# A change to a kernel

A Trainium2 kernel in raw Bass. Each change is traced through the code before it is run; then its result is given, and at the end why.

## The inputs

The reference program's inputs, by name, type and shape:

~~~text
x: float32 [64, 128, 128]
ctx_1024: float32 [64, 120, 128]
L0_xattn_Wq: float32 [128, 128]
L0_xattn_bq: float32 [128]
L0_xattn_Wk: float32 [128, 128]
L0_xattn_bk: float32 [128]
L0_xattn_Wv: float32 [128, 128]
L0_xattn_bv: float32 [128]
L0_ffn_router_w: float32 [8, 128]
L0_ffn_actor_w1: float32 [50, 128]
L0_ffn_actor_b1: float32 [50]
L0_ffn_actor_w2: float32 [6, 50]
L0_ffn_actor_b2: float32 [6]
L0_ffn_gate_w: float32 [8, 336, 128]
L0_ffn_up_w: float32 [8, 336, 128]
L0_ffn_down_w: float32 [8, 128, 336]
~~~

## The kernel

This version passes the check below. Parts that the changes do not touch are left out, as marked.

~~~python
from contextlib import ExitStack
import numpy as np
import concourse.bass as bass
from concourse import mybir
F32 = mybir.dt.float32
F16 = mybir.dt.float16
U32 = mybir.dt.uint32
ALU = mybir.AluOpType
ACT = mybir.ActivationFunctionType
AX = mybir.AxisListType
P = 128
BATCHES, CTX = 64, 120
BB = 4
NT = BB * P
NC = BB * CTX
BLOCKS = BATCHES // BB
EXPERTS, HIDDEN = 8, 336
ROWS = P // EXPERTS
TILES = HIDDEN // ROWS
ALL = BLOCKS * TILES
ACTOR, KMAX = 50, 6
# ... lines 22 to 24 left out
TINY = 2.0 ** -126
TANH_TOP = 30.0
# ... lines 27 to 33 stand in the diff
S_SCALE = 256.0
PART = TILES // 3
# ... lines 36 to 40 left out
def program(nc, x, ctx_t, consts, consts16, gate_t, up_t, down_t, out):
    x_blocks = x.rearrange("(t b p) d -> t p b d", b=BB, p=P)
    out_blocks = out.rearrange("(t b p) d -> t p b d", b=BB, p=P)
    ctx_blocks = ctx_t.rearrange("p (t n) -> t p n", n=NC)
    with ExitStack() as stack:
        def sb(name, shape, dt=F32):
            return stack.enter_context(nc.sbuf_tensor(name, shape, dt))
        def sem(name):
            return stack.enter_context(nc.semaphore(name))
        bank = [stack.enter_context(nc.psum_tensor(f"bank{k}", [P, 512], F32)) for k in range(8)]
        gate_bank, up_bank, y_bank, x0, x1 = bank[0:2], bank[2:5], bank[5], bank[6], bank[7]
# ... lines 52 to 58 left out
        wq_sb, wk_sb, wv_t, ar_t = (const(n) for n in (P, P, P, HALF))
        bq_col, bk_col, b1_col, is_actor = (const(1) for _ in range(4))
        logits_sb = const(2 * LOGITS)
        bv_sb, iota_sb = const(P), const(KMAX)
# ... lines 63 to 68 left out
        key_t, key_col = sb("key_t", [P, P]), sb("key_col", [P, 1])
# ... lines 70 to 77 left out
        raw = [sb(f"raw_{n}", [P, TILES * P]) for n in ("gate", "up", "down")]
        w_hi = [sb(f"{n}_hi", [P, TILES * P], F16) for n in ("gate", "up", "down")]
        w_lo = [sb(f"{n}_lo", [P, TILES * P], F16) for n in ("gate", "up", "down")]
# ... lines 81 to 90 left out
        x_in = [sb(f"x_in{k}", [P, BB, P]) for k in range(2)]
        ctx_in = [sb(f"ctx_in{k}", [P, NC]) for k in range(2)]
        x2_all = sb("x2_all", [P, BLOCKS, BB, P])
        stats1, stats2 = sb("stats1", [P, BB, 6]), sb("stats2", [P, BB, 6])
        mv1, mv2 = sb("mv1", [P, BB, 2]), sb("mv2", [P, BB, 2])
        ve1, ve2 = sb("ve1", [P, BB]), sb("ve2", [P, BB])
        less1, less2 = sb("less1", [P, BB]), sb("less2", [P, BB])
        rstd1, rstd2 = sb("rstd1", [P, BB]), sb("rstd2", [P, BB])
        shift1, shift2 = sb("shift1", [P, BB]), sb("shift2", [P, BB])
        xn_nat, xn2_nat = sb("xn_nat", [P, BB, P]), sb("xn2_nat", [P, BB, P])
# ... lines 101 to 106 stand in the diff
        sums, inv_sum = sb("sums", [P, BB]), sb("inv_sum", [P, BB])
        probs_t = sb("probs_t", [CTX, BB * P])
# ... lines 109 to 141 left out
        out_sb = [sb(f"out_sb{k}", [P, BB, P]) for k in range(2)]
        consts_in, consts16_in = sem("consts_in"), sem("consts16_in")
        weights_in = [sem(f"weights_in{n}") for n in range(9)]
        x_loaded = [sem(f"x_loaded{k}") for k in range(2)]
        ctx_loaded = [sem(f"ctx_loaded{k}") for k in range(2)]
        setup_act, setup_pool, setup_dve = sem("setup_act"), sem("setup_pool"), sem("setup_dve")
        w_stat, w_sum_ready, w_max_ready, w_turned, w_top_ready, w_spread, w_chain, w_mul_ready, y_scale_ready = (
            sem(n) for n in ("w_stat", "w_sum_ready", "w_max_ready", "w_turned", "w_top_ready", "w_spread", "w_chain",
                             "w_mul_ready", "y_scale_ready"))
        w_hi_done, w_lo_done, warm_ready = sem("w_hi_done"), sem("w_lo_done"), sem("warm_ready")
        ln1_stats, ln1_mv, ln1_ve, ln1_less, ln1_rstd, ln1_shift, xn_ready = (
            sem(n) for n in ("ln1_stats", "ln1_mv", "ln1_ve", "ln1_less", "ln1_rstd", "ln1_shift", "xn_ready"))
# ... lines 154 to 159 stand in the diff
        ln2_stats, ln2_mv, ln2_ve, ln2_less, ln2_rstd, ln2_shift, xn2_ready, t2_done, xn2t_ready = (
            sem(n) for n in ("ln2_stats", "ln2_mv", "ln2_ve", "ln2_less", "ln2_rstd", "ln2_shift", "xn2_ready",
                             "t2_done", "xn2t_ready"))
        hi_ready, lo_ready = sem("hi_ready"), sem("lo_ready")
        ar_top_ready, ar_hi_ready, ar_ready = sem("ar_top_ready"), sem("ar_hi_ready"), sem("ar_ready")
        halves_in = [sem(f"halves_in{k}") for k in range(2)]
        ah_done, a_ready, sq_ready, arg_ready, tanh_ready, gelu_ready, al_done, al_ready = (
            sem(n) for n in ("ah_done", "a_ready", "sq_ready", "arg_ready", "tanh_ready", "gelu_ready", "al_done",
                             "al_ready"))
        rmax_ready, rless_ready, rexp_ready, psum_ready, pinv_ready, prob_ready, apart_ready, ahead_ready = (
            sem(n) for n in ("rmax_ready", "rless_ready", "rexp_ready", "psum_ready", "pinv_ready",
# ... lines 171 to 178 left out
        gate_done, up_done, silu_ready, weighted_ready, hid_ready, hid_hi_ready, hid_lo_ready, down_done = (
            sem(n) for n in ("gate_done", "up_done", "silu_ready", "weighted_ready", "hid_ready", "hid_hi_ready",
                             "hid_lo_ready", "down_done"))
        y_ready, yt_done, out_ready = sem("y_ready"), sem("yt_done"), sem("out_ready")
        stored = [sem(f"stored{k}") for k in range(2)]
        def wait(eng, s, value):
            if not isinstance(value, int) or value > 0:
                eng.wait_ge(s, value)
        def is_block(n):
            return not isinstance(n, int) or 0 <= n < BLOCKS
        def is_tile(n):
# ... lines 190 to 195 stand in the diff
            k, c = WEIGHT_PARTS[n]
            return k, slice(c * PART * P, (c + 1) * PART * P)
        def turns(eng, turn):
            for t in range(LOOP_FIRST):
                turn(t, t % 2)
            with eng.Fori(LOOP_FIRST // 2, LOOP_END // 2) as i:
# ... lines 202 to 207 left out
        def _(sp):
# ... lines 209 to 211 left out
            def load_ctx(n, par):
                wait(sp, vp_done, n - 1)
                sp.dma_start(ctx_in[par][:], ctx_blocks[n]).then_inc(ctx_loaded[par], 16)
            def load_weights(k, w):
                for c in range(3):
                    cols = slice(c * PART * P, (c + 1) * PART * P)
                    sp.dma_start(raw[k][:, cols], w[:, cols]).then_inc(weights_in[3 * k + c], 16)
# ... lines 219 to 222 left out
            load_weights(0, gate_t)
            load_weights(1, up_t)
# ... lines 225 to 230 stand in the diff
            def turn(t, par):
                by_dma = is_block(t + 1) and not by_tensor(t + 1)
                if by_dma:
                    sp.wait_ge(hi_ready, t + 2)
                elif is_block(t - 2):
                    sp.wait_ge(out_ready, t - 1)
                if is_block(t - 2):
                    sp.dma_start(out_blocks[t - 2], out_sb[par][:]).then_inc(stored[par], 16)
                if by_dma:
                    turned(xn_hi[1 - par], xn2_hi).then_inc(halves_in[1 - par], 16)
                    sp.wait_ge(lo_ready, t + 2)
                if is_block(t + 3) and not (isinstance(t, int) and t == 0):
                    sp.dma_start(x_in[1 - par][:], x_blocks[t + 3]).then_inc(x_loaded[1 - par], 16)
                if by_dma:
# ... lines 245 to 251 stand in the diff
                    turned(unit_lo, spread_lo).then_inc(units_in, 16)
            turns(sp, turn)
            sp.wait_ge(out_ready, BLOCKS)
            sp.dma_start(out_blocks[BLOCKS - 1], out_sb[1][:]).then_inc(stored[1], 16)
            for par in range(2):
                sp.wait_ge(stored[par], 16 * (BLOCKS // 2))
        @block.tensor
        def _(pe):
            mm, transpose = nc.tensor.matmul, nc.tensor.transpose
            def turn_x(n, dst=x0):
                pe.wait_ge(xn_ready, n + 1)
                if dst is x0:
                    wait(pe, x2_ready, n)
                    if isinstance(n, int) and n == 2:
                        pe.wait_ge(bc_ready, 1)
                for b in range(BB):
                    last = transpose(dst[:, b * P:(b + 1) * P], xn_nat[:, b, :], ident_sb)
                last.then_inc(t1_done, 1)
            def key_weights():
                pe.wait_ge(wq_chain, 3)
                mm(gate_bank[0][:, 0:P], wk_sb, wq_even[:], start=True, stop=True)
                mm(gate_bank[0][:, P:P + 1], wq_even[:], bk_col, start=True, stop=True).then_inc(key_done, 1)
# ... lines 274 to 301 stand in the diff
                last.then_inc(st_done, 1)
            def score_broadcast(n):
                pe.wait_ge(st_ready, n + 1)
# ... lines 305 to 312 stand in the diff
            def actor_router(n):
                pe.wait_ge(xn2t_ready, n + 1)
                for odd in range(2):
                    tokens = xn2_t[:].rearrange("p (h s n) -> p s h n", h=2, s=2)[:, odd]
                    last = mm(x1[odd * HALF:(odd + 1) * HALF, 0:2 * P].rearrange("p (h n) -> p h n", h=2), ar_t, tokens,
                              start=True, stop=True)
                last.then_inc(ah_done, 1)
            def actor_router_split(n, par):
# ... lines 321 to 326 stand in the diff
                                           (ar_hi, xn_hi, False, True)):
                    for odd in range(2):
                        tokens = x[par][:].rearrange("p (h s n) -> p s h n", h=2, s=2)[:, odd]
                        last = mm(x1[odd * HALF:(odd + 1) * HALF, 0:2 * P].rearrange("p (h n) -> p h n", h=2), w[:],
                                  tokens, start=first, stop=final)
                last.then_inc(ah_done, 1)
            def probs_transposes(n, dst=x1):
                pe.wait_ge(exp_done, n + 1)
                if dst is x1:
# ... lines 336 to 341 stand in the diff
            def logits(n):
                pe.wait_ge(gelu_ready, n + 1)
                for h in range(2):
                    last = mm(x1[:, 2 * h * LOGITS:2 * (h + 1) * LOGITS], a_gelu2[:, h * P:(h + 1) * P], logits_sb,
                              start=True, stop=True)
                last.then_inc(al_done, 1)
            def result_transposes(n):
                pe.wait_ge(y_ready, n + 1)
                wait(pe, ptt_ready, upto(n + 3))
                wait(pe, al_ready, upto(n + 2))
                for b in range(BB):
# ... lines 353 to 366 stand in the diff
                mm(dst, w_lo[w][:, cols], hi, start=False, stop=False)
                return mm(dst, w_hi[w][:, cols], hi, start=False, stop=stop)
            def weights_turned(i, lo, hi):
                pe.wait_ge(w_max_ready, i + 1)
# ... lines 371 to 377 stand in the diff
                mm((gate_bank[0], y_bank)[i][:, P:P + hi - lo], w_top[0:hi - lo, i * P:(i + 1) * P],
                   consts_sb[0:hi - lo, 0:hi - lo], start=True, stop=True).then_inc(w_spread, 1)
            def gate(t, par, j):
# ... lines 381 to 386 stand in the diff
                elif j == 0:
                    pe.wait_ge(halves_in[par], 16 * (t - par))
                if isinstance(t, int) and t == 0 and j % PART == 0:
                    pe.wait_ge(w_lo_done, PARTS_BEFORE[0][j // PART])
                wait(pe, silu_ready, n - G_BANKS + 1)
                split_product(gate_bank[(par + j) % G_BANKS][:], 0, j, xn_hi[par][:], xn_lo[par][:], True, True)\
                    .then_inc(gate_done, 1)
            def up(t, par, j):
# ... lines 395 to 404 stand in the diff
            def down(t, par, j):
                n = TILES * t + j
                if isinstance(t, int) and t == 0 and j % PART == 0:
                    pe.wait_ge(w_lo_done, PARTS_BEFORE[2][j // PART])
                pe.wait_ge(hid_lo_ready, n + 1)
                if isinstance(t, int) and t == 0 and j == 0:
# ... lines 411 to 413 left out
                split_product(y_bank[:], 2, j, hid_hi[j % HRING][:], hid_lo[j % HRING][:], j == 0, j == TILES - 1)\
                    .then_inc(down_done, 1)
            def turn(t, par):
                nxt = 1 - par
                for j in range(TILES):
                    if isinstance(t, int) and t == 0 and j == 2:
# ... lines 420 to 426 stand in the diff
                    elif j == 5 and is_block(t + 1):
                        actor_router_split(t + 1, nxt)
                    if j == 4 and is_block(t + 2):
                        turn_x(t + 2)
                    if j == 7 and is_block(t + 2):
# ... lines 432 to 438 stand in the diff
                    if j == 14 and is_block(t + 2):
# ... lines 440 to 453 stand in the diff
                            if j == max(FIRST_DOWN + k // 2, k + LAG):
                                down(t, par, k)
                    elif is_tile(TILES * t + j - LAG):
# ... lines 457 to 461 left out
            for _ in range(WARM):
                mm(gate_bank[1][:], xn_hi[1][:, 0:P], xn_hi[1][:], start=True, stop=True)
            pe.wait_ge(consts_in, 16)
# ... lines 465 to 491 stand in the diff
            af = nc.scalar.activation
            def weight_high(n):
                k, cols = weight_part(n)
                act.wait_ge(w_mul_ready, 1 if k < 2 else 2)
                af(w_hi[k][:, cols], raw[k][:, cols], ACT.Copy, scale=w_mul[:, k:k + 1]).then_inc(w_hi_done, 1)
# ... lines 497 to 502 left out
            def norm1(n, par, lo, hi):
                act.wait_ge(ln1_shift, n + 1)
                wait(act, t1_done, n)
                for b in range(lo, hi):
                    last = af(xn_nat[:, b, :], x_in[par][:, b, :], ACT.Identity, bias=shift1[:, b:b + 1],
                              scale=rstd1[:, b:b + 1])
                if hi == BB:
                    last.then_inc(xn_ready, 1)
            def norm2(n, lo, hi):
                act.wait_ge(ln2_shift, n + 1)
                if isinstance(n, int) and n == 2:
                    act.wait_ge(t2_done, 2)
                else:
                    act.wait_ge(lo_ready, n)
                for b in range(lo, hi):
                    last = af(xn2_nat[:, b, :], x2_all[:, n, b, :], ACT.Identity, bias=shift2[:, b:b + 1],
                              scale=rstd2[:, b:b + 1])
                if hi == BB:
                    last.then_inc(xn2_ready, 1)
# ... lines 522 to 525 left out
            def turned_x2(n):
# ... lines 527 to 529 left out
                af(xn2_t[:], x1[:], ACT.Copy).then_inc(xn2t_ready, 1)
            def x2_high(n, par):
                act.wait_ge(xn2t_ready, n + 1)
                wait(act, up_done, TILES * (n - 1))
                af(xn_hi[par][:], xn2_t[:], ACT.Copy).then_inc(hi_ready, 1)
            def token_high(n):
                act.wait_ge(xn2_ready, n + 1)
                af(xn2_hi[:], xn2_nat[:].rearrange("p b d -> p (b d)"), ACT.Copy).then_inc(hi_ready, 1)
            def actor_high():
                act.wait_ge(w_mul_ready, 2)
# ... lines 540 to 547 stand in the diff
                if isinstance(n, int) and n == 2:
                    act.wait_ge(ar_ready, 1)
                af(a_sb[:], x1[:, 0:2 * P], ACT.Identity, bias=b1_col,
                   scale=1.0 if by_tensor(n) else ar_scale[:]).then_inc(a_ready, 1)
            def square(n):
                act.wait_ge(a_ready, n + 1)
                af(x1[:, 0:2 * P], x1[:, 0:2 * P], ACT.Square, bias=b1_root[:],
                   scale=sq_scale[:] if by_tensor(n) else ar_root[:]).then_inc(sq_ready, 1)
# ... lines 556 to 559 left out
            def exps(n):
                act.wait_ge(below_ready, n + 1)
                wait(act, pt_done, n)
                wait(act, sum_ready, n)
                af(probs[:].rearrange("p b n -> p (b n)"), below[:], ACT.Exp).then_inc(exp_done, 1)
# ... lines 565 to 568 left out
            def turned_probs(n, src=x1):
                act.wait_ge(pt_done, n + 1)
                wait(act, o_done, n)
                af(probs_t[:], src[0:CTX, :], ACT.Copy).then_inc(ptt_ready, 1)
            def score_copy(n):
                act.wait_ge(st_done, n + 1)
                wait(act, bc_done, n)
                af(score_t[:], x0[0:2 * EXPERTS, :].bitcast(F16)[:, 0:NT], ACT.Copy).then_inc(st_ready, 1)
            def score_spread(n, par):
                act.wait_ge(bc_done, n + 1)
                wait(act, weighted_ready, TILES * (n - 1))
                af(score_bc[par][:], x0[:], ACT.Copy).then_inc(bc_ready, 1)
# ... lines 581 to 597 left out
            def gated(t, par, j):
                n = TILES * t + j
                act.wait_ge(gate_done, n + 1)
                wait(act, weighted_ready, n - RING + 1)
                af(silu[j % RING][:], gate_bank[(par + j) % G_BANKS][:], ACT.Silu, scale=silu_scale[:])\
                    .then_inc(silu_ready, 1)
            def turn(t, par):
                nxt = 1 - par
                for j in range(TILES):
                    if j == 3 and is_block(t - 1):
                        result_copy(t - 1)
                    if is_tile(TILES * t + j - 1):
                        if j >= 1:
# ... lines 611 to 624 stand in the diff
                        square(t + 1)
                    if j == 5 and is_block(t + 2):
# ... lines 627 to 629 left out
                    if j == 9 and (is_block(t + 1) or is_block(t + 2)):
                        nc.scalar.preload_act_table(ACT.Exp)
                        if is_block(t + 1):
                            router_exps(t + 1)
                        if is_block(t + 2):
                            exps(t + 2)
                        nc.scalar.preload_act_table(ACT.Silu)
                    if j == 12 and is_block(t + 2):
                        turned_probs(t + 2)
                    if j == 13 and is_block(t + 3):
                        norm1(t + 3, nxt, 0, 2)
                    if j == 14 and is_block(t + 3):
# ... lines 642 to 648 stand in the diff
                    if j == 20 and is_block(t + 2):
                        norm2(t + 2, 2, BB)
                    if j == 0 and is_block(t + 1) and not by_tensor(t + 1):
# ... lines 652 to 659 stand in the diff
            act.dma_start(consts16_sb[:], consts16).then_inc(consts16_in, 16)
            act.wait_ge(consts_in, 16)
            nc.scalar.preload_act_table(ACT.Exp)
            act.wait_ge(key_done, 1)
            af(key_t[:], gate_bank[0][:, 0:P], ACT.Copy, scale=SCALE).then_inc(key_ready, 1)
            af(key_col[:], gate_bank[0][:, P:P + 1], ACT.Copy, scale=SCALE).then_inc(key_ready, 1)
            act.wait_ge(key_ready, 2)
            act.wait_ge(setup_dve, 4)
# ... lines 668 to 699 stand in the diff
        def _(pool):
# ... lines 701 to 713 left out
            def rstd_1(n):
                pool.wait_ge(ln1_mv, n + 1)
                wait(pool, xn_ready, n)
                g.tensor_tensor(ve1[:], mv1[:, :, 1], eps_sb[:], ALU.add).then_inc(ln1_ve, 1)
                g.tensor_tensor(less1[:], mv1[:, :, 0], neg_one[:], ALU.mult).then_inc(ln1_less, 1)
                pool.wait_ge(ln1_ve, n + 1)
                g.tensor_tensor(rstd1[:], ve1[:], neg_half[:], ALU.pow).then_inc(ln1_rstd, 1)
                pool.wait_ge(ln1_rstd, n + 1)
                pool.wait_ge(ln1_less, n + 1)
                g.tensor_tensor(shift1[:], less1[:], rstd1[:], ALU.mult).then_inc(ln1_shift, 1)
            def rstd_2(n):
                pool.wait_ge(ln2_mv, n + 1)
                wait(pool, xn2_ready, n)
                g.tensor_tensor(ve2[:], mv2[:, :, 1], eps_sb[:], ALU.add).then_inc(ln2_ve, 1)
                g.tensor_tensor(less2[:], mv2[:, :, 0], neg_one[:], ALU.mult).then_inc(ln2_less, 1)
                pool.wait_ge(ln2_ve, n + 1)
                g.tensor_tensor(rstd2[:], ve2[:], neg_half[:], ALU.pow).then_inc(ln2_rstd, 1)
# ... lines 731 to 736 stand in the diff
            def token_low(n):
                pool.wait_ge(hi_ready, n + 1)
                g.tensor_tensor(xn2_lo[:], xn2_nat[:].rearrange("p b d -> p (b d)"), xn2_hi[:], ALU.subtract)\
                    .then_inc(lo_ready, 1)
            def route_probs(n):
                pool.wait_ge(pinv_ready, n + 1)
                wait(pool, score_ready, n)
                g.tensor_tensor(prob[:], route_exp[:], over(p_inv[:], EXPERTS), ALU.mult).then_inc(prob_ready, 1)
# ... lines 745 to 794 left out
            def turn(t, par):
                nxt = 1 - par
                for j in range(TILES):
                    if is_tile(TILES * t + j + 1):
# ... lines 799 to 802 left out
                    if j == 6 and is_block(t + 3):
# ... lines 804 to 811 stand in the diff
                    if j == 12 and is_block(t + 1):
# ... lines 813 to 819 left out
                    if j == 17 and is_block(t + 2):
# ... lines 821 to 835 stand in the diff
        def _(dve):
# ... lines 837 to 842 left out
            def weight_tops(i, lo, hi):
                dve.wait_ge(w_stat, 3)
                dve.wait_ge(w_sum_ready, 3 * i + 3)
                if i == 1:
                    dve.wait_ge(ar_top_ready, 1)
                v.tensor_reduce(w_max[:, lo:hi], w_abs[:, lo:hi, :], AX.X, ALU.max).then_inc(w_max_ready, 1)
# ... lines 849 to 883 left out
            def weight_low(n):
                k, cols = weight_part(n)
                dve.wait_ge(w_hi_done, n + 1)
                v.scalar_tensor_tensor(w_lo[k][:, cols], raw[k][:, cols], w_mul[:, k:k + 1], w_hi[k][:, cols],
                                       ALU.mult, ALU.subtract).then_inc(w_lo_done, 1)
            def stats_1(n, par):
                dve.wait_ge(x_loaded[par], 8 * (n - par) + 16)
                wait(dve, ln1_mv, n)
                for b in range(BB):
                    last = v.bn_stats(stats1[:, b, :], x_in[par][:, b, :])
# ... lines 894 to 897 left out
            def aggregate_1(n):
                for b in range(BB):
                    last = v.bn_aggr(mv1[:, b, :], stats1[:, b, :])
                last.then_inc(ln1_mv, 1)
            def stats_2_waits(n):
                dve.wait_ge(x2_ready, n + 1)
                wait(dve, ln2_mv, n)
            def stats_2(n):
                for b in range(BB):
                    last = v.bn_stats(stats2[:, b, :], x2_all[:, n, b, :])
                last.then_inc(ln2_stats, 1)
            def aggregate_2_waits(n):
                dve.wait_ge(ln2_stats, n + 1)
                wait(dve, ln2_shift, n)
            def aggregate_2(n):
                for b in range(BB):
                    last = v.bn_aggr(mv2[:, b, :], stats2[:, b, :])
                last.then_inc(ln2_mv, 1)
            def norm1(n, par):
                dve.wait_ge(ln1_rstd, n + 1)
                wait(dve, t1_done, n)
                for b in range(BB):
                    last = v.tensor_scalar(xn_nat[:, b, :], x_in[par][:, b, :], mv1[:, b, 0:1], rstd1[:, b:b + 1],
                                           ALU.subtract, ALU.mult)
                last.then_inc(xn_ready, 1)
            def norm2(n):
                dve.wait_ge(ln2_rstd, n + 1)
                wait(dve, t2_done, n)
                for b in range(BB):
                    last = v.tensor_scalar(xn2_nat[:, b, :], x2_all[:, n, b, :], mv2[:, b, 0:1], rstd2[:, b:b + 1],
                                           ALU.subtract, ALU.mult)
                last.then_inc(xn2_ready, 1)
            def row_max(n, src=x0):
                dve.wait_ge(e_done, n + 1)
                wait(dve, below_ready, n)
                v.tensor_reduce(row_top[:], src[:, 0:NC].rearrange("p (b n) -> p b n", b=BB), AX.X, ALU.max)\
                    .then_inc(top_ready, 1)
            def row_below(n, src=x0):
                dve.wait_ge(top_ready, n + 1)
                wait(dve, exp_done, n)
                v.tensor_tensor(below[:].rearrange("p (b n) -> p b n", b=BB),
                                src[:, 0:NC].rearrange("p (b n) -> p b n", b=BB),
                                row_top[:].unsqueeze(2).broadcast_to([P, BB, CTX]), ALU.subtract)\
                    .then_inc(below_ready, 1)
            def row_sum(n):
                dve.wait_ge(exp_done, n + 1)
                wait(dve, inv_ready, n)
                v.tensor_reduce(sums[:], probs[:], AX.X, ALU.add).then_inc(sum_ready, 1)
                dve.wait_ge(sum_ready, n + 1)
                wait(dve, x2_ready, n)
                v.reciprocal(inv_sum[:], sums[:]).then_inc(inv_ready, 1)
            def values(n, src=x0):
                dve.wait_ge(vp_done, n + 1)
                wait(dve, o_done, n)
                v.tensor_tensor(v_sb[:].rearrange("p (b d) -> p b d", b=BB),
                                src[0:CTX, :].rearrange("p (b d) -> p b d", b=BB),
                                bv_sb[0:CTX, :].unsqueeze(1).broadcast_to([CTX, BB, P]), ALU.add).then_inc(v_ready, 1)
            def residual(n, par, lo, hi, src=x0):
                dve.wait_ge(o_done, n + 1)
                dve.wait_ge(inv_ready, n + 1)
                for b in range(lo, hi):
                    last = v.scalar_tensor_tensor(x2_all[:, n, b, :], src[:, b * P:(b + 1) * P], inv_sum[:, b:b + 1],
                                                  x_in[par][:, b, :], ALU.mult, ALU.add)
                if hi == BB:
                    last.then_inc(x2_ready, 1)
# ... lines 963 to 1039 left out
            def turn(t, par):
                nxt = 1 - par
                for j in range(TILES):
# ... lines 1043 to 1048 left out
                    if j == 7 and is_block(t + 2):
                        row_max(t + 2)
                    if j == 8 and is_block(t + 2):
                        row_below(t + 2)
                    if j == 8 and is_block(t + 1):
                        router_less(t + 1)
                        actor_logits(t + 1)
                    if j == 10 and is_block(t + 1):
# ... lines 1057 to 1063 stand in the diff
                    if j == 13 and is_block(t + 1):
                        route_rank(t + 1)
                        count_first(t + 1)
                    if j == 14 and is_block(t + 2):
                        residual(t + 2, par, 0, 2)
# ... lines 1069 to 1128 left out
            row_max(0)
            row_below(0)
            values(0, up_bank[2])
            row_sum(0)
            weight_magnitude(1)
            residual(0, 0, 0, BB)
            stats_2_waits(0)
            stats_2(0)
# ... lines 1137 to 1172 stand in the diff
           L0_ffn_gate_w, L0_ffn_up_w, L0_ffn_down_w):
    import concourse.bacc as bacc
# ... lines 1175 to 1223 left out
~~~

## The check

Each version is built for the chip and then run in the instruction-level simulator with its race detector on. The run must end, and the outputs must be finite and agree with the reference within bounds. A version can fail by a data race, a semaphore race, a deadlock, NaN or inf, wrong values, a read of memory that it has not written, or a refusal by the build. The simulator fills memory that was never written with NaN and refuses most reads of bytes that still belong to an earlier tile.

## Change 1, to the kernel above

~~~diff
--- before.py
+++ after.py
@@ -27,7 +27,9 @@
 LEAD, LAG = 2, 3
 LOOP_FIRST, LOOP_END, LAST_TURN = 4, 12, BLOCKS
 G_BANKS, U_BANKS, RING, HRING = 2, 3, 3, 7
-WARM = 9
+WARM = 14
+EARLY = range(2, 6)
+EARLY_GATES, EARLY_UPS, EARLY_SILUS = 5, 3, 3
 HALF, LOGITS = 64, KMAX + EXPERTS
 W_TOP = (2.0 ** 8, 2.0 ** 15, 2.0 ** 15, 2.0 ** 8)
 H_SCALE = 2.0 ** -7
@@ -101,6 +103,8 @@
         xn_t, xn2_t = sb("xn_t", [P, NT]), sb("xn2_t", [P, NT])
         k_t = sb("k_t", [P, NC])
         v_sb = sb("v_sb", [CTX, BB * P])
+        k_early = {n: sb(f"k_early{n}", [P, NC]) for n in EARLY}
+        v_early = {n: sb(f"v_early{n}", [CTX, BB * P]) for n in (1, *EARLY)}
         row_top = sb("row_top", [P, BB])
         below = sb("below", [P, NC])
         probs = sb("probs", [P, BB, CTX])
@@ -154,6 +158,8 @@
         wq_chain, key_done, key_ready = sem("wq_chain"), sem("key_done"), sem("key_ready")
         t1_done, xnt_ready, kp_done, kt_ready, vp_done, v_ready = (
             sem(n) for n in ("t1_done", "xnt_ready", "kp_done", "kt_ready", "vp_done", "v_ready"))
+        v_raw_ready, v_early_ready = sem("v_raw_ready"), sem("v_early_ready")
+        ctx_early_in = {n: sem(f"ctx_early_in{n}") for n in EARLY[2:]}
         e_done, top_ready, below_ready, exp_done, sum_ready, inv_ready, pt_done, ptt_ready, o_done, x2_ready = (
             sem(n) for n in ("e_done", "top_ready", "below_ready", "exp_done", "sum_ready", "inv_ready", "pt_done",
                              "ptt_ready", "o_done", "x2_ready"))
@@ -190,6 +196,23 @@
             return not isinstance(n, int) or 0 <= n < ALL
         def upto(n):
             return min(n + 1, BLOCKS) if isinstance(n, int) else n + 1
+        def begun(t, j, early):
+            return isinstance(t, int) and t == 0 and j < early
+        def is_early(n):
+            return isinstance(n, int) and n in EARLY
+        def keys_of(n):
+            return k_early[n] if is_early(n) else k_t
+        def values_of(n):
+            return v_early[n] if isinstance(n, int) and n in v_early else v_sb
+        def ctx_of(n, par):
+            return out_sb[par][:].rearrange("p b d -> p (b d)")[:, 0:NC] if is_early(n) and n in ctx_early_in else ctx_in[par][:]
+        def wait_ctx(eng, n, par):
+            if is_early(n) and n in ctx_early_in:
+                eng.wait_ge(ctx_early_in[n], 16)
+            else:
+                eng.wait_ge(ctx_loaded[par], 8 * (n - par) + (16 if isinstance(n, int) and n < 4 else 0))
+        def values_made(n):
+            return n + 1 if isinstance(n, int) and n == 0 else n - 4
         def by_tensor(n):
             return isinstance(n, int) and n < 2
         def weight_part(n):
@@ -225,6 +248,9 @@
             load_weights(2, down_t)
             for n in range(2, 4):
                 load_ctx(n, n % 2)
+            for n in ctx_early_in:
+                sp.dma_start(ctx_of(n, n % 2), ctx_blocks[n]).then_inc(ctx_early_in[n], 16)
+            for n in range(2, 4):
                 load_x(n, n % 2)
             def turned(dst, src):
                 return sp.dma_start(dst[:].rearrange("p (b n) -> p b n", b=BB), src[:], transpose=True)
@@ -245,7 +271,7 @@
                     turned(xn_lo[1 - par], xn2_lo).then_inc(halves_in[1 - par], 16)
                 if is_block(t + 1):
                     sp.wait_ge(spread_lo_ready, t + 1)
-                if is_block(t + 4):
+                if is_block(t + 4) and not is_early(t + 4):
                     sp.dma_start(ctx_in[par][:], ctx_blocks[t + 4]).then_inc(ctx_loaded[par], 16)
                 if is_block(t + 1):
                     turned(unit_hi, spread_hi).then_inc(units_in, 16)
@@ -274,28 +300,33 @@
             def energies(n, dst=x0):
                 pe.wait_ge(xnt_ready, n + 1)
                 pe.wait_ge(kt_ready, n + 1)
+                if isinstance(n, int) and n == 1:
+                    pe.wait_ge(x2_ready, 1)
                 for b in range(BB):
                     last = mm(dst[:, b * CTX:(b + 1) * CTX], xn_t[:, b * P:(b + 1) * P],
-                              k_t[:, b * CTX:(b + 1) * CTX], start=True, stop=True)
+                              keys_of(n)[:, b * CTX:(b + 1) * CTX], start=True, stop=True)
                 last.then_inc(e_done, 1)
             def values(n, par, dst=x0):
-                pe.wait_ge(ctx_loaded[par], 8 * (n - par) + 16)
+                wait_ctx(pe, n, par)
                 if dst is x0:
                     pe.wait_ge(below_ready, n + 1)
                 for b in range(BB):
-                    last = mm(dst[0:CTX, b * P:(b + 1) * P], ctx_in[par][:, b * CTX:(b + 1) * CTX], wv_t,
+                    last = mm(dst[0:CTX, b * P:(b + 1) * P], ctx_of(n, par)[:, b * CTX:(b + 1) * CTX], wv_t,
                               start=True, stop=True)
                 last.then_inc(vp_done, 1)
             def attend(n, dst=x0):
                 pe.wait_ge(ptt_ready, n + 1)
-                pe.wait_ge(v_ready, n + 1)
-                for b in range(BB):
-                    last = mm(dst[:, b * P:(b + 1) * P], probs_t[:, b * P:(b + 1) * P], v_sb[:, b * P:(b + 1) * P],
-                              start=True, stop=True)
+                if isinstance(n, int) and n in v_early:
+                    pe.wait_ge(v_early_ready, n)
+                else:
+                    pe.wait_ge(v_ready, values_made(n))
+                for b in range(BB):
+                    last = mm(dst[:, b * P:(b + 1) * P], probs_t[:, b * P:(b + 1) * P],
+                              values_of(n)[:, b * P:(b + 1) * P], start=True, stop=True)
                 last.then_inc(o_done, 1)
             def score_transposes(n):
                 pe.wait_ge(s16_ready, n + 1)
-                wait(pe, x2_ready, upto(n + 1))
+                pe.wait_ge(below_ready, 2)
                 for b in range(BB):
                     last = transpose(x0[0:2 * EXPERTS, :].bitcast(F16)[:, b * P:(b + 1) * P], score16[:, b, :],
                                      ident16_sb)
@@ -305,8 +336,10 @@
                 mm(x0[:], sel_sb, score_t[:], start=True, stop=True).then_inc(bc_done, 1)
             def turn_x2(n):
                 pe.wait_ge(xn2_ready, n + 1)
-                wait(pe, kt_ready, upto(n + 1))
-                wait(pe, out_ready, n - 2)
+                if n == 0:
+                    pe.wait_ge(ptt_ready, 1)
+                else:
+                    pe.wait_ge(al_ready, 1)
                 for b in range(BB):
                     last = transpose(x1[:, b * P:(b + 1) * P], xn2_nat[:, b, :], ident_sb)
                 last.then_inc(t2_done, 1)
@@ -321,6 +354,7 @@
                 pe.wait_ge(halves_in[par], 16 * (n - par))
                 if isinstance(n, int) and n == 2:
                     pe.wait_ge(ar_ready, 1)
+                    pe.wait_ge(ptt_ready, 3)
                 wait(pe, kt_ready, upto(n + 1))
                 wait(pe, out_ready, n - 2)
                 for w, x, first, final in ((ar_hi, xn_lo, True, False), (ar_lo, xn_hi, False, False),
@@ -336,6 +370,8 @@
                     wait(pe, al_ready, upto(n - 1))
                 if isinstance(n, int) and n < 2:
                     pe.wait_ge(kt_ready, n + 1)
+                if isinstance(n, int) and n == 1:
+                    pe.wait_ge(v_raw_ready, 3)
                 for b in range(BB):
                     last = transpose(dst[0:CTX, b * P:(b + 1) * P], probs[:, b, :], ident_sb)
                 last.then_inc(pt_done, 1)
@@ -353,14 +389,14 @@
                     last = transpose(x1[:, b * P:(b + 1) * P], y_sb[:, b * P:(b + 1) * P], ident_sb)
                 last.then_inc(yt_done, 1)
             def keys(n, par, dst=x1):
-                pe.wait_ge(ctx_loaded[par], 8 * (n - par) + 16)
+                wait_ctx(pe, n, par)
                 if dst is x1:
                     wait(pe, out_ready, n - 3)
                     wait(pe, ptt_ready, n)
                     wait(pe, al_ready, n - 1)
                 if isinstance(n, int) and n == 0:
                     pe.wait_ge(key_ready, 2)
-                mm(dst[:, 0:NC], key_t[:], ctx_in[par][:], start=True, stop=True).then_inc(kp_done, 1)
+                mm(dst[:, 0:NC], key_t[:], ctx_of(n, par), start=True, stop=True).then_inc(kp_done, 1)
             def split_product(dst, w, tile, hi, lo, start, stop):
                 cols = slice(tile * P, (tile + 1) * P)
                 mm(dst, w_hi[w][:, cols], lo, start=start, stop=False)
@@ -371,7 +407,7 @@
                 if i == 0:
                     pe.wait_ge(key_ready, 2)
                 else:
-                    pe.wait_ge(v_ready, 2)
+                    pe.wait_ge(x2_ready, 2)
                 transpose((gate_bank[0], y_bank)[i][0:hi - lo, 0:P], w_max[:, lo:hi], ident_sb).then_inc(w_turned, 1)
             def weights_spread(i, lo, hi):
                 pe.wait_ge(w_top_ready, 2 * i + 2)
@@ -381,6 +417,8 @@
                 n = TILES * t + j
                 if isinstance(t, int) and t == 0 and j == 0:
                     pe.wait_ge(w_mul_ready, 1)
+                if isinstance(t, int) and t == 0 and j == 1:
+                    pe.wait_ge(kt_ready, 5)
                 if j == 0 and by_tensor(t):
                     pe.wait_ge(hi_ready, t + 1)
                     pe.wait_ge(lo_ready, t + 1)
@@ -395,10 +433,9 @@
                 n = TILES * t + j
                 if isinstance(t, int) and t == 0 and j % PART == 0:
                     pe.wait_ge(w_lo_done, PARTS_BEFORE[1][j // PART])
-                if isinstance(t, int) and t == 0 and j < U_BANKS:
-                    pe.wait_ge(x2_ready, 2)
+                if isinstance(t, int) and t == 0 and j == 0:
+                    pe.wait_ge(kt_ready, 6)
                     pe.wait_ge(ptt_ready, 2)
-                    pe.wait_ge(v_ready, 2)
                 wait(pe, hid_lo_ready, n - U_BANKS + 1)
                 split_product(up_bank[j % U_BANKS][:], 1, j, xn_hi[par][:], xn_lo[par][:], True, True)\
                     .then_inc(up_done, 1)
@@ -420,7 +457,7 @@
                         weights_turned(1, 2, 4)
                     if isinstance(t, int) and t == 0 and j == 4:
                         weights_spread(1, 2, 4)
-                    if j == 1 and by_tensor(t + 1):
+                    if j == 3 and by_tensor(t + 1):
                         turn_x2(t + 1)
                     if j == 5 and by_tensor(t + 1):
                         actor_router(t + 1)
@@ -432,7 +469,7 @@
                         energies(t + 2)
                     if j == 8 and is_block(t + 1):
                         logits(t + 1)
-                    if j == 10 and is_block(t + 2):
+                    if j == 10 and is_block(t + 2) and not is_early(t + 2):
                         values(t + 2, par)
                     if j == 12 and is_block(t + 2):
                         probs_transposes(t + 2)
@@ -440,14 +477,14 @@
                         attend(t + 2)
                     if j == 15 and is_block(t - 1):
                         result_transposes(t - 1)
-                    if j == 18 and is_block(t + 3):
+                    if j == 18 and is_block(t + 3) and not is_early(t + 3):
                         keys(t + 3, nxt)
-                    if is_tile(TILES * t + j + LEAD):
+                    if is_tile(TILES * t + j + LEAD) and not begun(t, j + LEAD, EARLY_GATES):
                         if j + LEAD < TILES:
                             gate(t, par, j + LEAD)
                         else:
                             gate(t + 1, nxt, j + LEAD - TILES)
-                    if is_tile(TILES * t + j):
+                    if is_tile(TILES * t + j) and not begun(t, j, EARLY_UPS):
                         up(t, par, j)
                     if isinstance(t, int) and t == 0:
                         for k in range(TILES):
@@ -465,27 +502,47 @@
             pe.wait_ge(consts16_in, 16)
             key_weights()
             keys(0, 0)
+            turn_x(0)
+            keys(1, 1, up_bank[1])
+            energies(0)
             values(0, 0, up_bank[2])
-            keys(1, 1, up_bank[1])
-            turn_x(0)
-            energies(0)
             values(1, 1, y_bank)
             probs_transposes(0)
             turn_x(1, up_bank[0])
             attend(0)
-            energies(1, up_bank[0])
+            energies(1)
+            keys(2, 0, gate_bank[1])
+            pe.wait_ge(v_ready, 1)
+            values(2, 0, up_bank[2])
+            weights_turned(0, 0, 2)
+            pe.wait_ge(xnt_ready, 2)
+            keys(3, 1, up_bank[0])
             turn_x2(0)
-            weights_turned(0, 0, 2)
-            probs_transposes(1, up_bank[1])
             weights_spread(0, 0, 2)
             actor_router(0)
-            attend(1, up_bank[0])
+            values(3, 1, up_bank[1])
+            pe.wait_ge(kt_ready, 3)
+            keys(4, 0, gate_bank[1])
+            pe.wait_ge(v_raw_ready, 2)
+            values(4, 0, up_bank[2])
             logits(0)
+            pe.wait_ge(kt_ready, 4)
+            keys(5, 1, up_bank[0])
             gate(0, 0, 0)
+            probs_transposes(1, up_bank[1])
             gate(0, 0, 1)
+            pe.wait_ge(v_raw_ready, 1)
+            values(5, 1, y_bank)
+            gate(0, 0, 2)
+            up(0, 0, 0)
             score_transposes(0)
+            pe.wait_ge(v_raw_ready, 5)
+            attend(1, y_bank)
             score_broadcast(0)
-            keys(2, 0)
+            gate(0, 0, 3)
+            up(0, 0, 1)
+            up(0, 0, 2)
+            gate(0, 0, 4)
             turns(pe, turn)
         @block.scalar
         def _(act):
@@ -540,8 +597,12 @@
                 af(ar_hi[:], ar_t, ACT.Copy, scale=w_mul[:, 3:4]).then_inc(ar_hi_ready, 1)
             def keys(n, src=x1):
                 act.wait_ge(kp_done, n + 1)
-                wait(act, e_done, n)
-                af(k_t[:], src[:, 0:NC], ACT.Identity, bias=key_col[:]).then_inc(kt_ready, 1)
+                if not is_early(n):
+                    wait(act, e_done, n)
+                af(keys_of(n)[:], src[:, 0:NC], ACT.Identity, bias=key_col[:]).then_inc(kt_ready, 1)
+            def values(n, src):
+                act.wait_ge(vp_done, n + 1)
+                af(v_early[n][:], src[0:CTX, :], ACT.Copy).then_inc(v_raw_ready, 1)
             def actor(n):
                 act.wait_ge(ah_done, n + 1)
                 wait(act, gelu_ready, n)
@@ -611,14 +672,13 @@
                             high(t, j - 1)
                         else:
                             high(t - 1, TILES - 1)
-                    if is_tile(TILES * t + j + LEAD):
+                    if is_tile(TILES * t + j + LEAD) and not begun(t, j + LEAD, EARLY_SILUS):
                         if j + LEAD < TILES:
                             gated(t, par, j + LEAD)
                         else:
                             gated(t + 1, nxt, j + LEAD - TILES)
-                    if j == 1 and by_tensor(t + 1):
+                    if j == 3 and by_tensor(t + 1):
                         turned_x2(t + 1)
-                    if j == 2 and by_tensor(t + 1):
                         x2_high(t + 1, nxt)
                     if j == 5 and is_block(t + 1):
                         actor(t + 1)
@@ -642,7 +702,7 @@
                         norm1(t + 3, nxt, 2, BB)
                     if j == 16 and is_block(t + 1):
                         spread_high(t + 1)
-                    if j == 18 and is_block(t + 3):
+                    if j == 18 and is_block(t + 3) and not is_early(t + 3):
                         keys(t + 3)
                     if j == 19 and is_block(t + 2):
                         norm2(t + 2, 0, 2)
@@ -652,8 +712,6 @@
                         token_high(t + 1)
                     if isinstance(t, int) and t == 0 and j == 5:
                         actor_high()
-                    if isinstance(t, int) and t == 0 and j == 0:
-                        keys(2)
                     if isinstance(t, int) and t == 0 and j in HIGH_AT:
                         weight_high(HIGH_AT[j])
             act.dma_start(consts_sb[:], consts).then_inc(consts_in, 16)
@@ -668,32 +726,41 @@
             act.wait_ge(setup_pool, 9)
             keys(0)
             turned_x(0)
-            norm1(1, 1, 0, 2)
             keys(1, up_bank[1])
+            norm1(1, 1, 0, BB)
             exps(0)
-            norm1(1, 1, 2, BB)
             turned_probs(0)
             turned_x(1, up_bank[0])
+            values(1, y_bank)
             weight_sums(3)
             weight_sums(4)
             weight_sums(5)
-            exps(1)
+            keys(2, gate_bank[1])
+            values(2, up_bank[2])
             weight_sums(6)
+            keys(3, up_bank[0])
             turned_x2(0)
             x2_high(0, 0)
-            turned_probs(1, up_bank[1])
             actor(0)
             square(0)
+            weight_high(0)
             tanh(0)
-            weight_high(0)
+            values(3, up_bank[1])
+            exps(1)
             router_exps(0)
+            nc.scalar.preload_act_table(ACT.Silu)
+            keys(4, gate_bank[1])
             weight_high(1)
-            nc.scalar.preload_act_table(ACT.Silu)
+            values(4, up_bank[2])
+            keys(5, up_bank[0])
+            turned_probs(1, up_bank[1])
+            gated(0, 0, 0)
+            values(5, y_bank)
+            gated(0, 0, 1)
+            score_copy(0)
+            gated(0, 0, 2)
+            score_spread(0, 0)
             weight_sums(7)
-            gated(0, 0, 0)
-            score_copy(0)
-            gated(0, 0, 1)
-            score_spread(0, 0)
             weight_sums(8)
             turns(act, turn)
         @block.gpsimd
@@ -731,6 +798,26 @@
                 pool.wait_ge(ln2_rstd, n + 1)
                 pool.wait_ge(ln2_less, n + 1)
                 g.tensor_tensor(shift2[:], less2[:], rstd2[:], ALU.mult).then_inc(ln2_shift, 1)
+            def value_bias(n):
+                pool.wait_ge(v_raw_ready, n)
+                g.tensor_tensor(v_early[n][:].rearrange("p (b d) -> p b d", b=BB),
+                                v_early[n][:].rearrange("p (b d) -> p b d", b=BB),
+                                bv_sb[0:CTX, :].unsqueeze(1).broadcast_to([CTX, BB, P]), ALU.add)\
+                    .then_inc(v_early_ready, 1)
+            def norm1(n, par):
+                pool.wait_ge(ln1_shift, n + 1)
+                wait(pool, t1_done, n)
+                for b in range(BB):
+                    last = g.tensor_scalar(xn_nat[:, b, :], x_in[par][:, b, :], mv1[:, b, 0:1], rstd1[:, b:b + 1],
+                                           ALU.subtract, ALU.mult)
+                last.then_inc(xn_ready, 1)
+            def norm2(n):
+                pool.wait_ge(ln2_shift, n + 1)
+                wait(pool, t2_done, n)
+                for b in range(BB):
+                    last = g.tensor_scalar(xn2_nat[:, b, :], x2_all[:, n, b, :], mv2[:, b, 0:1], rstd2[:, b:b + 1],
+                                           ALU.subtract, ALU.mult)
+                last.then_inc(xn2_ready, 1)
             def x2_low(n, par):
                 pool.wait_ge(hi_ready, n + 1)
                 g.tensor_tensor(xn_lo[par][:], xn2_t[:], xn_hi[par][:], ALU.subtract).then_inc(lo_ready, 1)
@@ -804,8 +891,16 @@
                         rstd_1(t + 3)
                     if j == 1 and is_block(t + 1) and not by_tensor(t + 1):
                         token_low(t + 1)
-                    if j == 3 and by_tensor(t + 1):
+                    if j == 4 and by_tensor(t + 1):
                         x2_low(t + 1, nxt)
+                    if isinstance(t, int) and t == 0 and j == 0:
+                        rstd_2(1)
+                        norm2(1)
+                    if isinstance(t, int) and t == 0 and j == 1:
+                        rstd_1(2)
+                        norm1(2, 0)
+                    if isinstance(t, int) and t == 0 and j == 7:
+                        value_bias(5)
                     if j == 11 and is_block(t + 1):
                         route_probs(t + 1)
                         count_less(t + 1)
@@ -821,15 +916,17 @@
                         rstd_2(t + 2)
             rstd_1(0)
             rstd_1(1)
+            value_bias(1)
             rstd_2(0)
+            value_bias(2)
             x2_low(0, 0)
-            rstd_2(1)
+            value_bias(3)
             route_probs(0)
             count_less(0)
             count_places(0)
             rank_over(0)
             split_scores(0)
-            rstd_1(2)
+            value_bias(4)
             weigh(0, 0, 0)
             turns(pool, turn)
         @block.vector
@@ -1057,7 +1154,8 @@
                         router_sum(t + 1)
                     if j == 11 and is_block(t + 2):
                         row_sum(t + 2)
-                        values(t + 2)
+                        if not is_early(t + 2):
+                            values(t + 2)
                     if j == 12 and is_block(t + 1):
                         count_far(t + 1)
                         route_ahead(t + 1)
@@ -1137,36 +1235,33 @@
             aggregate_2_waits(0)
             aggregate_2(0)
             weight_magnitude(2)
-            row_max(1, up_bank[0])
-            row_below(1, up_bank[0])
+            weight_tops(0, 0, 2)
             norm2(0)
-            weight_tops(0, 0, 2)
-            values(1, y_bank)
             weight_top(0, 0, 2)
-            row_sum(1)
+            row_max(1)
             weight_scales(0, 0, 2)
+            row_below(1)
             actor_arg(0)
-            residual(1, 1, 0, BB, up_bank[0])
             actor_gelu(0)
-            stats_2_waits(1)
-            stats_2(1)
-            aggregate_2_waits(1)
-            aggregate_2(1)
+            weight_low(0)
             router_less(0)
             actor_logits(0)
             router_sum(0)
-            weight_low(0)
+            weight_low(1)
             count_far(0)
             route_ahead(0)
             route_rank(0)
             count_first(0)
             scores(0)
+            row_sum(1)
             stats_1(2, 0)
             aggregate_1_waits(2)
             aggregate_1(2)
-            weight_low(1)
-            norm2(1)
-            norm1(2, 0)
+            residual(1, 1, 0, BB, y_bank)
+            stats_2_waits(1)
+            stats_2(1)
+            aggregate_2_waits(1)
+            aggregate_2(1)
             turns(dve, turn)
 def kernel(x, ctx_1024, L0_xattn_Wq, L0_xattn_bq, L0_xattn_Wk, L0_xattn_bk, L0_xattn_Wv, L0_xattn_bv,
            L0_ffn_router_w, L0_ffn_actor_w1, L0_ffn_actor_b1, L0_ffn_actor_w2, L0_ffn_actor_b2,
~~~

### Trace

**Step 1. Hunks in order.**
1. `WARM` 14; `EARLY` = 2..5; `EARLY_GATES, EARLY_UPS, EARLY_SILUS = 5, 3, 3`.
2. New SBUF: `k_early` 2..5, `v_early` 1..5. New semaphores: `v_raw_ready`, `v_early_ready`, `ctx_early_in` 4, 5.
3. Helpers `begun`, `keys_of`, `values_of`, `ctx_of` (contexts 4 and 5 lie in `out_sb`), `wait_ctx`, `values_made`.
4. SP loads contexts 4 and 5 early and skips them in turns 0 and 1.
5. PE: changed waits in `energies`, `attend`, `score_transposes`, `turn_x2`, `actor_router_split`, `probs_transposes`, `weights_turned`, `gate`, `up`; `turn_x2(1)` at j=3; early keys and values skipped in turns; new prologue over `gate_bank`, `up_bank`, `y_bank`, `x0`, `x1`.
6. ACT: `keys` to `k_early`, new `values`, three early `gated`, new prologue.
7. Pool: `value_bias`, `norm1(2)`, `norm2(1)`, moved `rstd_2(1)`, `rstd_1(2)`, `x2_low(1)`.
8. DVE: early values skipped, prologue reordered.

**Step 2. Context counts.** `ctx_in[0]` receives 0, 2, 6, 8: counts 16, 32, 48, 64. `wait_ctx` gives 16 for n=0, 32 for n=2, 8·6 = 48 for n=6. For parity 1: 16, 32, and n=7 gives 48. In the loop, n=9 gives 64, the fourth load of parity 1. The counts fit. The slice of `out_sb` is 480 of 512 columns. Its later output writes follow transposes that PE issues after `keys(5)` and `values(5)`, and TensorE matmuls complete in program order.

**Step 3. PSUM banks in the prologue.**
- `up_bank[0]`: `turn_x(1)`, then `wait_ge(xnt_ready, 2)`, `keys(3)`, `wait_ge(kt_ready, 4)`, `keys(5)`, and `up(0,0,0)` waits `kt_ready` 6.
- `up_bank[1]`: `keys(1)`, `kt_ready` 2 inside `energies(1)`, `values(3)`, `v_raw_ready` 3 in `probs_transposes(1)`, `ptt_ready` 2 in `up`.
- `up_bank[2]`: `values(0)`, `v_ready` 1, `values(2)`, `v_raw_ready` 2, `values(4)`. Does `up(0,0,2)` wait for `v_raw_ready` 4? `pe.wait_ge(v_raw_ready, 5)` stands before it, ahead of `attend(1, y_bank)`.
- `y_bank`: `values(1)`, `v_raw_ready` 1, `values(5)`, `v_raw_ready` 5, `attend(1)`, then `weights_turned(1)` waits `x2_ready` 2.
- `gate_bank[1]`: `keys(2)`, `kt_ready` 3, `keys(4)`, `kt_ready` 5 in gate j=1.
- `gate_bank[0]`: `w_mul_ready` 1 guards gate 0; gate 2 waits silu 1, gate 4 waits silu 3.

No bank is rewritten ahead of its reader.

**Step 4. `x0` and `x1`.** `energies(1)` waits `x2_ready` 1, hence `residual(0)` has read `x0`. `score_transposes(0)` waits `below_ready` 2, the last reader of `energies(1)`. Is the fixed number 2 wrong for later blocks? SP's `turned(unit_hi, spread_hi)` serves blocks t+1 from 1 on, and `turn_x` waits `bc_ready` only for n=2, so the tensor form appears to be for block 0. `turn_x2(0)` waits `ptt_ready` 1; `turn_x2(1)` waits `al_ready` 1, after `logits(0)` was read. `probs_transposes(2)` leaves data in `x1` that `actor_router_split(2)` would overwrite; its added `ptt_ready` 3 covers that. For n=3, `out_ready` 1 covers `result_transposes(0)`; for n=5, `kt_ready` 7 covers `keys(6)`.
`attend(2)` now follows energies in `x0` without a values pass; `ptt_ready` 3 comes after `exp_done` 3, which comes after `below_ready` 3.

**Step 5. `v_ready` and `v_early_ready`.** DVE `values` runs for 0, then 6, 7 and on. `values_made(6)` = 2, the second increment; n=7 gives 3. ACT makes raw values 1, 2, 3, 4, 5 in order, and `value_bias(n)` waits n. `attend(5)` is in turn 3; `value_bias(5)` is in Pool turn 0, j=7. The ACT evacuations write every byte of `v_early[n]` first.

**Step 6. Cycle search.** SP issues contexts 2 and 3 after `vp_done` 1 and 2, both early on PE. DVE `weight_top(0)` needs `weights_turned(0)`, which waits only earlier DVE work. `weight_scales` needs the spread, reached after `turn_x2(0)`, whose `norm2(0)` precedes it on DVE. ACT `weight_high(0)` follows `square(0)` and needs `w_mul_ready` 1, already possible; `tanh(0)` follows `actor_arg(0)`. `exps(1)` needs `below_ready` 2, before `actor_arg` on DVE. `gated(0,0,0)` follows `turned_probs(1)`, whose transposes PE issues before gate 1. PE gate 2 needs silu 1, gate 3 silu 2, gate 4 silu 3; ACT has exactly three, with `score_copy` fed by `score_transposes` issued before gate 3. DVE `residual(1)` needs `attend(1)`, after scores are split; `scores(0)` precedes it. `x_in[0]` for `stats_1(2)` can be loaded after `residual(0)`. Nothing closes a ring.

**Step 7. First turn.** Skips: PE j=0..2 omit gates 2..4, j=3 issues gate 5; ups 0..2 omitted, up 3 at j=3. ACT omits 2, issues 3 at j=1. No tile is doubled. The `up` in the prologue waits `PARTS_BEFORE[1][0]`, a left-out value; DVE has done two lows there, and third-kind weights need `w_mul_ready` 2, so these two can only be gate or up parts. Which parts is not visible. Pool j=0 does tile 1, then `rstd_2(1)` and `norm2(1)`; PE needs `xn2_ready` 2 at j=3. Pool j=1 does `norm1(2)`; PE needs `xn_ready` 3 at j=4.

**Step 8. Statistics now read by Pool.** `aggregate_2` waits only `ln2_shift` n, which Pool raises before `norm2(1)` reads `mv2`. Could DVE overwrite `mv2` for block 2? It first needs `residual(2)`, hence `attend(2)`, which PE issues after waiting `xn2_ready` 2. That closes it. The like question for `mv1`: block 3's aggregation lies in left-out DVE lines before j=7. Pool issues tile 3's `weigh` after `norm1(2)`, so DVE work on tile 3 or later would order it. Its exact j is unseen, and `rstd_1(t + 3)` sits at j=6.
Mixed increments of `xn_ready` by DVE, ACT and Pool are chained by `t1_done`; `xn2_ready` by `t2_done`.

**Step 9. Operands and space.** Pool touches only SBUF in the new functions, as required since GpSimd cannot access PSUM. ACT reads PSUM. Added SBUF is 4·1920 + 5·2048 = 17920 bytes per partition; the visible large buffers leave ample room, though the total cannot be formed.

**Step 10. Weighing.** No fault follows from the printed lines. The riskiest new access is Pool's read of `mv1` in `norm1(2)` against block 3's aggregation, with its closing line partly unseen; the similar `mv2` read is closed by `pe.wait_ge(xn2_ready, n + 1)` ahead of `attend(2)`. The riskiest bank reuse, `up_bank[2]`, is closed by `pe.wait_ge(v_raw_ready, 5)`. The forecast is a pass, with a data race as the main alternative.

Verdict before the run: it passes the check (chance of passing: 80 in 100).

### Result

The version passed the check. It also gave the right result on a Trainium2 chip.

## Why change 1 passed

A near version failed with a semaphore race:

~~~text
SemaphoreRace: PE (I-310) waits for semaphore $148 ctx_early_in >= 16, which can be met by SP (I-69) (incremented it to 16) and also by SP (I-70) (incremented it to 32): on hardware the wait may pass after either.
~~~

From that version to this one:

~~~diff
--- before.py
+++ after.py
@@ -159,5 +159,6 @@
         t1_done, xnt_ready, kp_done, kt_ready, vp_done, v_ready = (
             sem(n) for n in ("t1_done", "xnt_ready", "kp_done", "kt_ready", "vp_done", "v_ready"))
-        v_raw_ready, v_early_ready, ctx_early_in = sem("v_raw_ready"), sem("v_early_ready"), sem("ctx_early_in")
+        v_raw_ready, v_early_ready = sem("v_raw_ready"), sem("v_early_ready")
+        ctx_early_in = {n: sem(f"ctx_early_in{n}") for n in EARLY[2:]}
         e_done, top_ready, below_ready, exp_done, sum_ready, inv_ready, pt_done, ptt_ready, o_done, x2_ready = (
             sem(n) for n in ("e_done", "top_ready", "below_ready", "exp_done", "sum_ready", "inv_ready", "pt_done",
@@ -205,8 +206,8 @@
             return v_early[n] if isinstance(n, int) and n in v_early else v_sb
         def ctx_of(n, par):
-            return out_sb[par][:].rearrange("p b d -> p (b d)")[:, 0:NC] if is_early(n) and n >= 4 else ctx_in[par][:]
+            return out_sb[par][:].rearrange("p b d -> p (b d)")[:, 0:NC] if is_early(n) and n in ctx_early_in else ctx_in[par][:]
         def wait_ctx(eng, n, par):
-            if is_early(n) and n >= 4:
-                eng.wait_ge(ctx_early_in, 16 * (n - 3))
+            if is_early(n) and n in ctx_early_in:
+                eng.wait_ge(ctx_early_in[n], 16)
             else:
                 eng.wait_ge(ctx_loaded[par], 8 * (n - par) + (16 if isinstance(n, int) and n < 4 else 0))
@@ -248,6 +249,6 @@
             for n in range(2, 4):
                 load_ctx(n, n % 2)
-            for n in range(4, 6):
-                sp.dma_start(ctx_of(n, n % 2), ctx_blocks[n]).then_inc(ctx_early_in, 16)
+            for n in ctx_early_in:
+                sp.dma_start(ctx_of(n, n % 2), ctx_blocks[n]).then_inc(ctx_early_in[n], 16)
             for n in range(2, 4):
                 load_x(n, n % 2)
~~~

The place most easily broken is the early load of contexts 4 and 5. SP starts both with no wait between them: `for n in ctx_early_in: sp.dma_start(...).then_inc(ctx_early_in[n], 16)`. PE reads them in `keys(4, 0, gate_bank[1])` and `keys(5, 1, up_bank[0])`. The line that keeps this right is `ctx_early_in = {n: sem(f"ctx_early_in{n}") for n in EARLY[2:]}`. Each semaphore gets one DMA, so `eng.wait_ge(ctx_early_in[n], 16)` can be met only by the complete transfer that it guards.

The near version had a single `ctx_early_in` with waits of `16 * (n - 3)`: 16 for context 4 and 32 for context 5. The message names PE I-310 waiting for 16, met by SP I-69 (to 16) or SP I-70 (to 32). I-310 is likely the wait in `keys(4)`: only n = 4 gives 16, and PE issues `keys(4)` before `values(4)`, which has the same wait.

The rule is in the message and in the Trainium skill's page "DMA: Bandwidth & Descriptors": a DMA raises its semaphore in parts as its engines finish, and a DMA's writes are not ordered after an earlier DMA's writes, even on one queue. Parts of context 5 could fill the count while part of context 4 has not landed. That outcome on a chip was not run.

The trace in hindsight. The forecast was right, but the trace never tested the decisive point. Step 1 lists "`ctx_early_in` 4, 5" and step 2 counts only `ctx_loaded`; no step asks whether the two early loads share a semaphore. Steps 3 and 4 do close the bank reuse.

Step 6 is false at "which waits only earlier DVE work": `weights_turned(0)` also waits `key_ready` 2, raised by ACT. The wait is met early, so no ring follows. Step 8 is false at "`aggregate_2` waits only `ln2_shift` n": it also waits `ln2_stats` n + 1.

Steps 6, 7 and 8 rest partly on left-out lines: `load_x`, `PARTS_BEFORE`, Pool's `weigh` and DVE's block 3 aggregation. The pass settles the `mv1` doubt for the simulator.

To carry over. When a change issues several DMAs without waits between them and consumers wait for each one separately, check that each DMA in flight has its own semaphore; on a shared one, a threshold below the total of the DMAs in flight does not identify which transfer landed.
